# A change to a kernel

A Trainium2 kernel in raw Bass. Each change is traced through the code before it is run; then its result is given, and at the end why.

## The inputs

From the reference program:

~~~python
kernel_name = 'mk_vit_tower_d2_tok_img256_r4_b7e58d'
~~~

The reference program's inputs, by name, type and shape:

~~~text
x: float32 [8, 3, 128, 128]
L0_tok_Wp: float32 [768, 64]
L0_tok_bp: float32 [64]
L0_tok_W1: float32 [2, 64]
L0_tok_b1: float32 [64]
L0_tok_W2: float32 [64, 64]
L0_tok_b2: float32 [64]
L0_attn_gamma: float32 [64]
L0_attn_beta: float32 [64]
L0_attn_Wq: float32 [64, 256]
L0_attn_Wk: float32 [64, 256]
L0_attn_Wv: float32 [64, 256]
L0_attn_Wg: float32 [64, 256]
L0_attn_bg: float32 [256]
L0_attn_Wo: float32 [256, 64]
L0_attn_bo: float32 [64]
L0_ffn_Wr: float32 [64, 64]
L0_ffn_br: float32 [64]
L0_ffn_W1: float32 [64, 64, 128]
L0_ffn_b1: float32 [64, 128]
L0_ffn_W2: float32 [64, 128, 64]
L0_ffn_b2: float32 [64, 64]
L1_attn_W1: float32 [64, 64]
L1_attn_W2: float32 [64, 64]
L1_attn_bias: float32 [64]
L1_attn_memory_weights: float32 [41, 64]
L1_ffn_route_id: int32 [64]
L1_ffn_Wi: float32 [128, 64]
L1_ffn_bi: float32 [128]
L1_ffn_Wr: float32 [2, 16, 128, 128]
L1_ffn_br: float32 [2, 16, 128]
L1_ffn_Ws: float32 [2, 1, 128, 128]
L1_ffn_bs: float32 [2, 1, 128]
L1_ffn_Wo: float32 [64, 128]
L1_ffn_bo: float32 [64]
~~~

## The kernel

This version passes the check below. Parts that the changes do not touch are left out, as marked.

~~~python
from contextlib import ExitStack
import concourse.bass as bass
from concourse import mybir
F32 = mybir.dt.float32
F32R = mybir.dt.float32r
BF16 = mybir.dt.bfloat16
I32 = mybir.dt.int32
U32 = mybir.dt.uint32
ALU = mybir.AluOpType
ACT = mybir.ActivationFunctionType
AX = mybir.AxisListType
P = 128
B, CH, IMG, PATCH = 8, 3, 128, 16
NP = IMG // PATCH
T = NP * NP
N = B * T
J = N // P
TJ = T // J
D = 64
HEADS, HC = 8, 32
E, HID = 64, 128
TAPS = 40
PAIRS = TAPS // 2 + 1
NL, NE = 2, 16
EPS = 1e-5
SCALE = 1.0 / (HC ** 0.5) / (T ** 0.5)
POS = dict(grid=(3, N), pos_w1=(3, D))
EARLY = dict(ident=(P, P), fold=(P, D), pos_w2=(D + 2, D), gamma=(P, 1), beta=(P, 1),
             bg=(P, HEADS), expert_no=(P, E), off_head=(D, D), part_no=(P, 1), bo_row=(P, D))
LATE = dict(route=(P, T), wr=(D + 1, E), b1_t=(HID, E), b2e=(E, D), w2c=(P, D), mw_t=(P, PAIRS + 1), w1c=(D, D),
            bias_row=(P, D), wi_t=(D, HID), bi=(HID, 1), bs=(HID, NL), ws=(HID, NL * HID), br=(NE, NL * HID),
            wo2_t=(HID, D), bo2_row=(P, D))
KB = CH * PATCH * PATCH // P
Z_BANKS = (0, 2, 5, 7)
Y_BANKS = (3, 6, 4, 1)
QUAD = len(Z_BANKS)
RING = 6
LEAD = 4
# ... lines 39 to 55 stand in the diff
CHUNK = GROUPS // J
PITCH = 40
# ... lines 58 to 65 stand in the diff
            return ctx.enter_context(nc.sbuf_tensor(name, shape, dt))
        def sem(name):
            return ctx.enter_context(nc.semaphore(name))
        banks = ctx.enter_context(nc.psum_tensor("banks", [P, 8, 512], F32))
        bank = [banks[:, i, :] for i in range(8)]
        gates_dram = nc.dram_tensor("gates_dram", (E, N), F32, kind="Internal")
# ... lines 72 to 82 stand in the diff
        grid = part(pos_table, POS, "grid")
        pos_w1 = part(pos_table, POS, "pos_w1")
        pos_w2 = part(early, EARLY, "pos_w2")
        gamma = part(early, EARLY, "gamma")
        beta = part(early, EARLY, "beta")
# ... lines 88 to 91 left out
        bo_row = part(early, EARLY, "bo_row")
# ... lines 93 to 95 left out
        b2e = part(late, LATE, "b2e")
        w2c = part(late, LATE, "w2c")
# ... lines 98 to 108 stand in the diff
        patches = wide[:, 0:KB * N].rearrange("p (k n) -> p k n", k=KB)
        wp = sb("wp", [P, KB, D])
        zeros = sb("zeros", [P, N], BF16)
        pos_hid = sb("pos_hid", [D + 2, N])
        room = sb("room", [P, 5 * TJ * D])
        emb_half = room[:, 9 * N:10 * N]
        h0b = sb("h0b", [P, J, D])
        h1 = sb("h1", [P, J, D])
        h2b = sb("h2b", [P, J, D])
        h3b = sb("h3b", [P, J, D])
        h4 = sb("h4", [P, J, D])
        stats = sb("stats", [P, J, 6])
        mean_var = sb("mean_var", [P, J, 2])
        std = sb("std", [P, J])
        rstd = sb("rstd", [P, J])
        eps = sb("eps", [P, 2])
        table_turn = sb("table_turn", [P, 2])
        centred = sb("centred", [P, J, D])
        xn = sb("xn", [P, J, D])
        mn_t = sb("mn_t", [P, 2, P])
# ... lines 129 to 145 left out
        x2_one = sb("x2_one", [D + 1, N])
        x2_two = sb("x2_two", [P, N])
        w1_two = sb("w1_two", [P, E // 2, HID])
        hb = sb("hb", [HID, HELD, N])
        w2e = sb("w2e", [HID, E, D])
# ... lines 151 to 157 left out
        chosen = sb("chosen", [P, 2, J, E])
        comb = sb("comb", [P, J, E])
        gates_sb = room[:, 0:RING * N].rearrange("p (i n) -> p i n", i=RING)
        c_t = room[0:D, 9 * N:10 * N]
        prod = wide[:, 5 * N:7 * N].rearrange("p (i n) -> p i n", i=2)
        half = sb("half", [P, N])
        mw_rel = sb("mw_rel", [P, PAIRS])
# ... lines 165 to 176 stand in the diff
        spaced_two = sb("spaced_two", [HID, GROUPS * PITCH])
        spaced = (wide[:, 0:GROUPS * PITCH], spaced_two[:, :])
        w_own = sb("w_own", [HID, OWN, NL, HID])
        w_room = room[:, 6 * N:9 * N].rearrange("p (g l o) -> p g l o", l=NL, o=HID)
        w_qkvg_old = w_qkvg[:, :, :, :].rearrange("p m h d -> p (m h d)").rearrange("p (g l o) -> p g l o", l=NL, o=HID)
# ... lines 182 to 188 stand in the diff
        dma_routed_sp = [sem(f"dma_routed_sp{c}") for c in range(J)]
        dma_w1 = [sem(f"dma_w1_{k}") for k in range(4)]
        zeroed = sem("zeroed")
        pool_step = sem("pool_step")
        dve_step = sem("dve_step")
        pos_made = sem("pos_made")
# ... lines 195 to 206 stand in the diff
        vt_made = sem("vt_made")
        vt_act = sem("vt_act")
# ... lines 209 to 214 left out
        att_turned = sem("att_turned")
        att_t_ready = sem("att_t_ready")
        o_made = sem("o_made")
        o_gated = sem("o_gated")
        h1_made = sem("h1_made")
# ... lines 220 to 225 stand in the diff
        bias_kept = sem("bias_kept")
        logit_made = sem("logit_made")
        table_step = sem("table_step")
# ... lines 229 to 236 stand in the diff
        out_made = sem("out_made")
        prod_ready = sem("prod_ready")
        acc_ready = sem("acc_ready")
        logits_read = sem("logits_read")
        t3_made = sem("t3_made")
        x3_turned = sem("x3_turned")
# ... lines 243 to 248 stand in the diff
        conv_kept = sem("conv_kept")
# ... lines 250 to 258 stand in the diff
        h4_ready = sem("h4_ready")
        h_kept = sem("h_kept")
        h1_kept = sem("h1_kept")
# ... lines 262 to 266 left out
        def groups(l, first, count):
            return spaced[l][:, first * PITCH:(first + count) * PITCH].rearrange("p (g c) -> p g c", c=PITCH)[:, :, 0:NP]
        def window(l, g):
# ... lines 270 to 276 stand in the diff
            return sum(1 for k in DVE_RELUS if k < n)
        by_expert = I["wr_t"].rearrange("h (l e) o -> h l e o", l=NL)
# ... lines 279 to 315 left out
        def _(pool):
            steps = [0]
            def kept(ins):
                steps[0] += 1
                ins.then_inc(pool_step, 1)
                pool.wait_ge(pool_step, steps[0])
            filled = [0]
            def fill(tile, value):
                filled[0] += 1
                nc.gpsimd.memset(tile, value).then_inc(zeroed, 1)
                pool.wait_ge(zeroed, filled[0])
            fill(zeros[:, :], 0.0)
            fill(pos_hid[D:D + 2, :], 1.0)
            fill(eps[:, 0:1], EPS)
# ... lines 330 to 335 stand in the diff
            pool.wait_ge(c_kept, 1)
            kept(nc.gpsimd.tensor_tensor(mw_rel[:, :], mw_t[:, 0:PAIRS], mw_t[:, PAIRS:PAIRS + 1].to_broadcast([P, PAIRS]), ALU.subtract))
            kept(nc.gpsimd.tensor_tensor(wc[:, :, :], mw_rel[:, 0:PE_PAIRS].unsqueeze(2).to_broadcast([P, PE_PAIRS, D]),
                                         w2c.unsqueeze(1).to_broadcast([P, PE_PAIRS, D]), ALU.mult))
            kept(nc.gpsimd.tensor_copy(wc[0:D, 0, :], w1c))
# ... lines 341 to 347 stand in the diff
            pool.wait_ge(proj_made, 2 * 4)
            pool.wait_ge(o_made, 2)
            pool.wait_ge(h1_made, 1)
            for k, g in enumerate(range(OWN, GROUPS)):
                pool.wait_ge(prod_ready, min(LATE_PACE[0] + k * LATE_PACE[1] // LATE_PACE[2], E // 2 + 1))
                fetch_routed(pool, dma_routed, g)
        @block.scalar
        def _(act):
            A = nc.scalar.activation
            def root(n, scale, which):
                act.wait_ge(var_ready, J * (n + 1))
                A(std[:, :], mean_var[:, :, 1], ACT.Sqrt, bias=eps[:, which:which + 1], scale=scale).then_inc(std_ready, 1)
# ... lines 360 to 376 stand in the diff
                  bank[QKV_BANKS[2 * m]][:, :].rearrange("p (h l b) -> p h l b", h=4, b=B), ACT.Copy).then_inc(proj_act, 1)
            act.wait_ge(sm_bias_ready, 1)
# ... lines 379 to 400 stand in the diff
                if s == GATE_STEP:
                    act.wait_ge(gap_ready, 1)
                    A(gap_exp[:, :], gap[:, :], ACT.Exp).then_inc(gap_exp_ready, 1)
# ... lines 404 to 406 left out
                A(hb[:, s % HELD, :], bank[Z_BANKS[s % QUAD]][:, :], ACT.Relu, bias=b1_t[:, expert_of(s):expert_of(s) + 1]).then_inc(h_relu, 1)
            act.wait_ge(table_step, 3)
            load_table(ACT.Sqrt, 0)
            root(2, 1.0, 0)
# ... lines 411 to 433 stand in the diff
                  bank[HID_BANKS[c]][:, 0:P].rearrange("p (y b x) -> p y b x", b=B, x=NP), ACT.Relu,
                  bias=bs[:, NL - 1:NL]).then_inc(ffn_relu, 1)
        @block.vector
        def _(dve):
            V = nc.vector
            steps = [0]
            def count(ins):
                steps[0] += 1
                ins.then_inc(dve_step, 1)
            def settle():
                dve.wait_ge(dve_step, steps[0])
# ... lines 445 to 470 stand in the diff
                              bank[QKV_BANKS[2 * m + 1]][:, :].rearrange("p (h l b) -> p h l b", h=4, b=B)).then_inc(proj_dve, 1)
# ... lines 472 to 474 left out
            V.tensor_scalar(sm_bias[:, :], sm_max[:, :], -SCALE, None, ALU.mult).then_inc(sm_bias_ready, 1)
# ... lines 476 to 481 left out
            V.tensor_scalar(att_t[:, :], bank[ATT_BANK][:, D:2 * D], 0.5, None, ALU.mult).then_inc(att_t_ready, 1)
            dve.wait_ge(g_half, HEADS)
            for k in range(4):
                dve.wait_ge(o_made, k // 2 + 1)
                ls = slice(4 * k, 4 * k + 4)
# ... lines 487 to 498 stand in the diff
            settle()
            V.tensor_tensor(gap[:, :], top8[:, :, 1], top8[:, :, 0], ALU.subtract).then_inc(gap_ready, 1)
            for j in range(J):
                V.max_index(top_i[:, j, :], top8[:, j, :], bank[Y_BANKS[TURN_PAIR]][:, j * E:(j + 1) * E]).then_inc(logits_read, 1)
# ... lines 503 to 511 left out
            V.tensor_tensor(comb[:, :, :], chosen[:, 0, :, :], chosen[:, 1, :, :], ALU.add).then_inc(comb_ready, 1)
            dve.wait_ge(c_turned, 1)
# ... lines 514 to 520 stand in the diff
            for n in DVE_RELUS:
                dve.wait_ge(h_made, n // 2 + 1)
                if n >= HELD:
# ... lines 524 to 529 stand in the diff
                dve.wait_ge(dma_gates[u], (i // RING + 1) * 32)
                if i >= 2:
                    dve.wait_ge(acc_ready, i - 1)
                V.tensor_tensor(prod[:, i % 2, :], bank[Y_BANKS[i % QUAD]][:, :], gates_sb[:, u, :], ALU.mult).then_inc(prod_ready, 1)
# ... lines 534 to 555 stand in the diff
                rows, lag, r = P if i < PAIRS - 1 else D, 2 * i * B, i % 2
                sums = x_taps[0:rows, r, lag:N]
                if i < PE_PAIRS + 2:
                    V.tensor_scalar(sums, xp[0:rows, 0:N - lag], mw_rel[0:rows, i:i + 1], None, ALU.mult).then_inc(taps_ready, 1)
                else:
# ... lines 561 to 569 stand in the diff
                    dve.wait_ge(token_made, J * l + c + 1)
                    V.tensor_tensor(ffn_t[:, c, :], bank[TOKEN_BANKS[c]][:, 0:HID], bias_t[:, l, c, :], ALU.add).then_inc(token_kept, 1)
            for c in range(J):
                dve.wait_ge(t5_made, c + 1)
                V.tensor_tensor(h4[:, c, :], bank[TOKEN_BANKS[c]][:, 0:D], h3b[:, c, :], ALU.add).then_inc(h4_ready, 1)
        @block.tensor
        def _(pe):
            mm = nc.tensor.matmul
# ... lines 578 to 617 stand in the diff
                        last = mm(bank[banks_of[h // 4]][q * D:(q + 1) * D, (h % 4) * P:(h % 4 + 1) * P],
                                  w_qkvg[:, m, h, :], mn_t[:, q, :], start=True, stop=True)
                    if h % 4 == 3:
                        last.then_inc(proj_made, 1)
# ... lines 622 to 628 stand in the diff
            pe.wait_ge(proj_dve, 2)
            for l in range(TJ):
                last = mm(bank[ATT_BANK][0:D, 0:D], q4[:, l, :, :].rearrange("p h b -> p (h b)"),
# ... lines 632 to 648 left out
            for c in range(2):
# ... lines 650 to 654 left out
                for k in range(4):
                    for r in range(2):
                        dst = bank[O_BANKS[2 * c + r]][:, 0:4 * D].rearrange("p (h l b) -> p h l b", h=HEADS, b=B)[:, :, k, :]
# ... lines 658 to 665 stand in the diff
            pe.wait_ge(dma["wo"], 16 * J)
            pe.wait_ge(o_gated, 4)
            for h in range(HEADS):
                for j in range(J):
                    rows = slice(j * HC, (j + 1) * HC)
                    last = mm(bank[WO_BANK + j][:, 0:D], o4[rows, h, :, :].rearrange("p l b -> p (l b)"), wo_rows[rows, h, :],
# ... lines 672 to 683 stand in the diff
                    pe.wait_ge(h_relu_dve, relus_by_dve(n))
            def first_layer(q):
                for i in (2 * q, 2 * q + 1):
                    if i % 8 == 0:
                        pe.wait_ge(dma_w1[i // 8], 32)
                    if q >= 1:
                        hidden_ready(2 * i - QUAD + 2)
                    for r in range(2):
                        rows = slice(r * D, (r + 1) * D)
                        last = mm(bank[Z_BANKS[(2 * i + r) % QUAD]][:, :], w1_two[rows, i, :], x2_two[rows, :], start=True, stop=True)
                    last.then_inc(h_made, 1)
# ... lines 695 to 713 left out
            for j in range(J):
# ... lines 715 to 787 stand in the diff
                        pe.wait_ge(dma_routed[c], 16 * (CHUNK - by_sp))
                    if by_sp:
                        pe.wait_ge(dma_routed_sp[c], 16 * by_sp)
                for k in range(4):
                    for t in range(4):
                        g = CHUNK * c + 4 * t + k
                        last = mm(bank[TOKEN_BANKS[c]][32 * t:32 * t + 32, 0:HID], window(l, g), routed_weights(g)[:, l, :], start=(k == 0), stop=(k == 3))
# ... lines 795 to 805 stand in the diff
                    turn_back(n - 2)
# ... lines 807 to 816 stand in the diff
    import numpy as np
    wide = np.zeros((height, sum(c for _, c in names.values())), np.float32)
    at = 0
# ... lines 820 to 831 left out
    last = np.float32(NP - 1)
# ... lines 833 to 862 left out
    qkvg = np.zeros((2, D, 4, HEADS, 2, HC), np.float32)
# ... lines 864 to 866 left out
    wo = np.zeros((J, HC, HEADS, J, D), np.float32)
    for j in range(J):
        wo[j, :, :, j, :] = w["L0_attn_Wo"].reshape(HEADS, HC, D).transpose(1, 0, 2)
    patches = x.reshape(B, CH, NP, PATCH, NP, PATCH).transpose(1, 3, 5, 2, 4, 0).reshape(KB, P, N)
    return dict(
        pos=table(POS, c, 3), early=table(EARLY, c), late=table(LATE, c),
        patches=patches.transpose(1, 0, 2), wp=w["L0_tok_Wp"].reshape(KB, P, D).transpose(1, 0, 2),
        qkvg=qkvg.reshape(P, 4, HEADS, D), wo_diag=wo.reshape(P, HEADS, J * D),
# ... lines 875 to 892 left out
~~~

## The check

Each version is built for the chip and then run in the instruction-level simulator with its race detector on. The run must end, and the outputs must be finite and agree with the reference within bounds. A version can fail by a data race, a semaphore race, a deadlock, NaN or inf, wrong values, a read of memory that it has not written, or a refusal by the build. The simulator fills memory that was never written with NaN and refuses most reads of bytes that still belong to an earlier tile. The race detector takes semaphore waits and drains, with what follows from them, as order. Queue order serves between TensorE's matmuls and transposes, except in the row-tile case below; on another engine it does not order a compute instruction's write after an earlier compute instruction's read, whatever the distance. It also counts as data races, when nothing orders them, two engines on one PSUM bank and 32-partition quadrant, reads included; two matmuls from different row tiles of one tiling mode into one bank and quadrant; and two Pool instructions in which different Q7 cores both read or both write the same 16 partitions, the cores being counted from each operand's start partition. A wait on an engine's compute instruction covers its earlier compute instructions. Most reads of SBUF or PSUM bytes last written under another tensor's name are refused, padding included.

## Change 1, to the kernel above

~~~diff
--- before.py
+++ after.py
@@ -39,17 +39,21 @@
 HELD = QUAD * LEAD
 QUAD_AFTER = (5, 7, 10, 12, 15, 18, 20, 23, 25, 28)
 DVE_RELUS = (13, 15, 17, 19)
-SUM_BANK = Z_BANKS[0]
+SUM_BANKS = (0, 2)
 TURN_PAIR = 3
-PE_PAIRS = 11
+PE_PAIRS = 10
 HALVES = (slice(0, N // 2), slice(N // 2, N))
-X2_BANKS, X3_BANKS, X4_BANKS = (6, 7), (1, 4), (5, 6)
+EMB_BANKS, POS_BANK, X1_BANKS = (0, 1), 6, (6, 7)
+X2_BANKS, X3_BANKS, X4_BANKS = (6, 7), (4, 7), (4, 5)
 O_BANKS = (6, 7, 1, 0)
 QKV_BANKS = (0, 1, 6, 7, 4, 5)
 ATT_BANK = 3
 VT_BANKS = (4, 5)
 WO_BANK = 2
 BR_BANKS = (6, 7)
+TOK_BANKS, TAP_BANK, T4_BANKS = (2, 4), 3, (0, 2)
+B2_BANK = Y_BANKS[TURN_PAIR]
+WI_AT = sum(LATE[n][1] for n in list(LATE)[:list(LATE).index("wi_t")])
 TOKEN_BANKS = (1, 2, 3, 7)
 HID_BANKS = (4, 0, 5, 6)
 GROUPS = N // NP
@@ -58,8 +62,8 @@
 LATE_PACE = (3, 3, 2)
 OWN, POOL_FIRST = 43, 25
 GATE_STEP = 4
-WARM = dict(start=9, embedding=3, norm_0=9, turned_0=4, att_turned=1, norm_1=6,
-            turned_1=4, norm_2=1, turned_2=2, filter=1, norm_3=2, turned_3=1)
+WARM = dict(wait=6, patches=3, norm_0=6, turned_0=2, att_turned=1, norm_1=8,
+            turned_1=2, norm_2=2, turned_2=2, norm_3=2, turned_3=1)
 def build_tower(nc, I, out):
     with ExitStack() as ctx:
         def sb(name, shape, dt=F32):
@@ -72,11 +76,11 @@
         pos_table = sb("pos_table", [3, N + D])
         early = sb("early", [P, sum(c for _, c in EARLY.values())])
         late = sb("late", [P, sum(c for _, c in LATE.values())])
-        def part(tile, table, name):
+        def part(tile, table, name, height=None):
             at = 0
             for n, (rows, cols) in table.items():
                 if n == name:
-                    return tile[0:rows, at:at + cols]
+                    return tile[0:height or rows, at:at + cols]
                 at += cols
         ident = part(early, EARLY, "ident")
         fold = part(early, EARLY, "fold")
@@ -98,11 +102,11 @@
         mw_t = part(late, LATE, "mw_t")
         w1c = part(late, LATE, "w1c")
         bias_row = part(late, LATE, "bias_row")
-        wi_t = part(late, LATE, "wi_t")
+        wi_two = part(late, LATE, "wi_t", P)
         bi = part(late, LATE, "bi")
         bs = part(late, LATE, "bs")
         ws = part(late, LATE, "ws")
-        br = part(late, LATE, "br").rearrange("e (l o) -> e l o", l=NL)
+        br = part(late, LATE, "br", P).rearrange("e (l o) -> e l o", l=NL)
         wo2_t = part(late, LATE, "wo2_t")
         bo2_row = part(late, LATE, "bo2_row")
         wide = sb("wide", [P, 8 * N])
@@ -165,12 +169,14 @@
         wc = sb("wc", [P, PE_PAIRS, D])
         x_taps = prod
         w_total = sb("w_total", [D, D])
+        total_rep = chosen[0:D, 0, 0:2, :].rearrange("p j e -> p (j e)").rearrange("p (l b) -> p l b", b=B)
+        x_once = wide[0:D, 7 * N:8 * N].rearrange("p (b t) -> p b t", b=B)
         xp = sb("xp", [P, B + N])
         total = sb("total", [D, B])
         route_f = sb("route_f", [P, NP, B])
-        mask_t = sb("mask_t", [NE, N])
+        mask_t = sb("mask_t", [P, N])
         ws_t = sb("ws_t", [HID, NL, HID])
-        x4_t = room[0:D, 9 * N:10 * N]
+        x4_t = room[:, 9 * N:9 * N + N // 2]
         bias_t = room[:, 0:2 * N].rearrange("p (l c o) -> p l c o", l=NL, c=J)
         ffn_t = room[:, 2 * N:3 * N].rearrange("p (c o) -> p c o", c=J)
         ffn_out = room[:, 3 * N:4 * N]
@@ -182,7 +188,7 @@
         w_wo_old = wo_rows[:, :, :].rearrange("p h d -> p (h d)").rearrange("p (g l o) -> p g l o", l=NL, o=HID)
         w_mn_old = mn_t[:, :, :].unsqueeze(1)
         w_gexp_old = gexp[:, :, :, :].rearrange("p h l b -> p (h l b)").rearrange("p (g l o) -> p g l o", l=NL, o=HID)
-        dma = {n: sem("dma_" + n) for n in ("pos", "early", "late", "wp", "qkvg", "wo", "w2e", "gates_out", "out")}
+        dma = {n: sem("dma_" + n) for n in ("pos", "early", "late", "wp", "qkvg", "wo", "w2e", "wi", "gates_out", "out")}
         dma_x = [sem(f"dma_x{k}") for k in range(KB // 2)]
         dma_gates = [sem(f"dma_gates{u}") for u in range(RING)]
         dma_routed = [sem(f"dma_routed{c}") for c in range(J)]
@@ -195,12 +201,14 @@
         pos_relu = sem("pos_relu")
         emb_made = sem("emb_made")
         emb_kept = sem("emb_kept")
+        emb_kept_dve = sem("emb_kept_dve")
         tok_made = sem("tok_made")
         var_ready = sem("var_ready")
         std_ready = sem("std_ready")
         x_norm = sem("x_norm")
         x1_turned = sem("x1_turned")
         mn_a = sem("mn_a")
+        mn_dve = sem("mn_dve")
         proj_made = sem("proj_made")
         proj_act = sem("proj_act")
         score_made = sem("score_made")
@@ -220,6 +228,7 @@
         x2_turned = sem("x2_turned")
         x2_kept = sem("x2_kept")
         x2_copied = sem("x2_copied")
+        x2_copied_dve = sem("x2_copied_dve")
         ws_kept = sem("ws_kept")
         spaced_clear = sem("spaced_clear")
         bias_made = sem("bias_made")
@@ -229,8 +238,10 @@
         gap_ready = sem("gap_ready")
         gap_exp_ready = sem("gap_exp_ready")
         comb_ready = sem("comb_ready")
+        b2_made = sem("b2_made")
         c_turned = sem("c_turned")
         c_kept = sem("c_kept")
+        b2_kept = sem("b2_kept")
         h_made = sem("h_made")
         h_relu = sem("h_relu")
         h_relu_dve = sem("h_relu_dve")
@@ -243,6 +254,7 @@
         xp_top = sem("xp_top")
         xp_low = sem("xp_low")
         total_ready = sem("total_ready")
+        total_kept = sem("total_kept")
         wc_ready = sem("wc_ready")
         taps_ready = sem("taps_ready")
         conv_made = sem("conv_made")
@@ -250,9 +262,11 @@
         t4_made = sem("t4_made")
         x4_turned = sem("x4_turned")
         x4_kept = sem("x4_kept")
+        x4_kept_dve = sem("x4_kept_dve")
         mask_ready = sem("mask_ready")
         ffn_made = sem("ffn_made")
         ffn_relu = sem("ffn_relu")
+        ffn_relu_dve = sem("ffn_relu_dve")
         token_made = sem("token_made")
         token_kept = sem("token_kept")
         t5_made = sem("t5_made")
@@ -270,7 +284,12 @@
             first = g * PITCH - g % 4 * NP
             return spaced[l][:, first:first + 32]
         def over(first):
-            return banks[:, first:first + J, 0:D]
+            return banks[:, first:first + J, 0:D].rearrange("p (s j) d -> p s j d", s=2)
+        def pairs(two):
+            a, b = two
+            return banks[:, a:b + 1:b - a, 0:2 * D].rearrange("p s (j d) -> p s j d", d=D)
+        def by_two(tile):
+            return tile[:, :, :].rearrange("p (s j) d -> p s j d", s=2)
         def expert_of(n):
             return n % 2 * E // 2 + n // 2
         def relus_by_dve(n):
@@ -330,6 +349,7 @@
             fill(eps[:, 1:2], EPS * EPS)
             fill(x2_one[D:D + 1, :], 1.0)
             fill(xp[D:P, 0:B], 0.0)
+            fill(mask_t[:, :], 0.0)
             pool.wait_ge(dma["late"], 16)
             for g in range(POOL_FIRST):
                 fetch_routed(pool, dma_routed, g)
@@ -341,7 +361,7 @@
             nc.gpsimd.tensor_tensor(w_total[:, :], mw_t[0:D, PAIRS:PAIRS + 1].to_broadcast([D, D]), w2c[0:D],
                                     ALU.mult).then_inc(wc_ready, 1)
             pool.wait_ge(wc_ready, 1)
-            pool.wait_ge(emb_made, 1)
+            pool.wait_ge(emb_made, 2)
             for l in range(NL):
                 nc.gpsimd.memset(spaced[l], 0.0).then_inc(spaced_clear, 1)
             pool.wait_ge(spaced_clear, NL)
@@ -360,17 +380,17 @@
             def load_table(func, k):
                 A(table_turn[:, k:k + 1], eps[:, 0:1], func).then_inc(table_step, 1)
             act.dma_start(pos_table[:, :], I["pos"]).then_inc(dma["pos"], 16)
-            act.wait_ge(zeroed, 6)
+            act.wait_ge(zeroed, 4)
             load_table(ACT.Sqrt, 0)
             act.wait_ge(pos_made, 1)
-            A(pos_hid[0:D, :], bank[3][0:D, :], ACT.Relu).then_inc(pos_relu, 1)
+            A(pos_hid[0:D, :].rearrange("p (t b) -> p t b", b=B), bank[POS_BANK][0:D, 0:T].unsqueeze(2).to_broadcast([D, T, B]),
+              ACT.Relu).then_inc(pos_relu, 1)
             act.wait_ge(emb_made, 1)
-            for cols in HALVES:
-                A(emb_half[:, cols], bank[0][:, cols], ACT.Copy).then_inc(emb_kept, 1)
+            A(emb_half[:, HALVES[0]], bank[EMB_BANKS[0]][:, HALVES[0]], ACT.Copy).then_inc(emb_kept, 1)
             root(0, 1.0 + EPS, 1)
             load_table(ACT.Exp, 1)
             act.wait_ge(x1_turned, 1)
-            A(mn_t[:, :, :].rearrange("p q n -> p (q n)"), bank[ATT_BANK][:, 0:2 * P], ACT.Identity, bias=beta, scale=gamma).then_inc(mn_a, 1)
+            A(mn_t[:, 0, :], bank[X1_BANKS[0]][:, 0:P], ACT.Identity, bias=beta, scale=gamma).then_inc(mn_a, 1)
             for m, dst in enumerate((q4, k4, v4)):
                 act.wait_ge(proj_made, 1 + 2 * m)
                 A(dst[:, :, 0:4, :].rearrange("p l h b -> p h l b"),
@@ -379,22 +399,20 @@
             A(sm_exp[:, :], sm[:, :], ACT.Exp, bias=sm_bias[:, 0:1], scale=SCALE, accum_out=sm_sum[:, 0:1]).then_inc(sm_exp_ready, 1)
             act.wait_ge(vt_made, 1)
             A(vt[:, 0:4, :].rearrange("p l c -> p (l c)"), bank[VT_BANKS[0]][:, :], ACT.Copy).then_inc(vt_act, 1)
-            act.wait_ge(x_norm, 1)
+            act.wait_ge(x_norm, 2)
             for h in range(HEADS):
                 act.wait_ge(proj_made, 7 + h // 4)
                 A(gexp[:, h, :, :].rearrange("p l b -> p (l b)"), bank[O_BANKS[2 + h // 4]][:, (h % 4) * P:(h % 4 + 1) * P], ACT.Tanh,
                   bias=half_bg[:, h:h + 1], scale=0.5).then_inc(g_half, 1)
             act.wait_ge(table_step, 1)
             load_table(ACT.Sqrt, 0)
+            act.wait_ge(dma["late"], 16)
+            act.dma_start(wi_two[D:P, :], I["late"][0:D, WI_AT:WI_AT + HID]).then_inc(dma["wi"], 16)
             root(1, 1.0, 0)
             act.wait_ge(table_step, 2)
             load_table(ACT.Exp, 1)
-            act.wait_ge(x_norm, 2)
-            A(h1[:, :, :], over(WO_BANK), ACT.Copy).then_inc(h1_kept, 1)
-            for k, cols in enumerate(HALVES):
-                act.wait_ge(x2_turned, k + 1)
-                A(x2_two[:, cols], bank[X2_BANKS[k]][:, HALVES[0]], ACT.Copy).then_inc(x2_copied, 1)
-            act.wait_ge(dma["late"], 16)
+            act.wait_ge(x2_turned, 2)
+            A(x2_two[:, HALVES[1]], bank[X2_BANKS[1]][:, HALVES[0]], ACT.Copy).then_inc(x2_copied, 1)
             for s in range(E):
                 if s in DVE_RELUS:
                     continue
@@ -411,23 +429,31 @@
             for k, cols in enumerate(HALVES):
                 act.wait_ge(x3_turned, k + 1)
                 A(xp[0:D, cols], bank[X3_BANKS[k]][0:D, HALVES[0]], ACT.Copy).then_inc(xp_top, 1)
-            for l in range(NL):
+            act.wait_ge(xp_top, 2)
+            for b in range(B):
+                A(x_once[:, b, :], xp[0:D, b:N:B], ACT.Copy, accum_out=total[:, b:b + 1]).then_inc(total_ready, 1)
+            act.wait_ge(total_ready, B)
+            A(total_rep[:, :, :], total[:, :].unsqueeze(1).to_broadcast([D, TJ, B]), ACT.Copy).then_inc(total_kept, 1)
+            def keep_bias(l):
                 act.wait_ge(bias_made, l + 1)
                 A(bias_t[:, l, :, :].rearrange("p c o -> p (c o)"), bank[BR_BANKS[l]][:, :], ACT.Copy).then_inc(bias_kept, 1)
+            keep_bias(0)
             act.wait_ge(conv_made, 1)
             for cols in HALVES:
-                A(half[:, cols], bank[2][:, cols], ACT.Copy).then_inc(conv_kept, 1)
+                A(half[:, cols], bank[TAP_BANK][:, cols], ACT.Copy).then_inc(conv_kept, 1)
             root(3, 1.0, 0)
-            for k, cols in enumerate(HALVES):
-                act.wait_ge(x4_turned, k + 1)
-                A(x4_t[:, cols].rearrange("p (y b x) -> p y b x", b=B, x=NP),
-                  bank[X4_BANKS[k]][0:D, HALVES[0]].rearrange("p (y x b) -> p y b x", b=B, x=NP), ACT.Copy).then_inc(x4_kept, 1)
+            keep_bias(1)
+            act.wait_ge(x4_turned, 1)
+            A(x4_t[:, 0:P].rearrange("p (y b x) -> p y b x", b=B, x=NP),
+              bank[X4_BANKS[0]][:, P:2 * P].rearrange("p (y x b) -> p y b x", b=B, x=NP), ACT.Copy).then_inc(x4_kept, 1)
             act.wait_ge(spaced_clear, NL)
-            for l in range(NL):
-                for c in range(J):
-                    act.wait_ge(ffn_made, J * l + c + 1)
-                    A(groups(l, CHUNK * c, CHUNK), bank[HID_BANKS[c]][:, 0:P].rearrange("p (g x) -> p g x", x=NP), ACT.Relu,
-                      bias=bi[:, 0:1] if l == 0 else bs[:, l - 1:l]).then_inc(ffn_relu, 1)
+            for n in range(NL * J):
+                l, c = n // J, n % J
+                if l == 0 and c % 2 == 1:
+                    continue
+                act.wait_ge(ffn_made, n + 1)
+                A(groups(l, CHUNK * c, CHUNK), bank[HID_BANKS[c]][:, 0:P].rearrange("p (g x) -> p g x", x=NP), ACT.Relu,
+                  bias=bi[:, 0:1] if l == 0 else bs[:, l - 1:l]).then_inc(ffn_relu, 1)
             for c in range(J):
                 act.wait_ge(ffn_made, J * NL + c + 1)
                 A(ffn_out[:, c * P:(c + 1) * P].rearrange("p (y x b) -> p y b x", b=B, x=NP),
@@ -445,26 +471,31 @@
             def kept(ins):
                 count(ins)
                 settle()
-            def res(b):
-                return bank[b][:, 0:J * D].rearrange("p (j d) -> p j d", j=J)
             def keep(n, src, bias, dst):
-                V.tensor_tensor(dst[:, :, :], src, bias.unsqueeze(1).to_broadcast([P, J, D]), ALU.add).then_inc(h_kept, 1)
-            def layer_norm(n, src, dst):
+                V.tensor_tensor(by_two(dst), src, bias.unsqueeze(1).unsqueeze(1).to_broadcast([P, 2, 2, D]), ALU.add).then_inc(h_kept, 1)
+            def layer_norm(n, src, made, steps_of):
                 for j in range(J):
-                    count(V.bn_stats(stats[:, j, :], src[:, j, :]))
+                    if j % 2 == 0:
+                        dve.wait_ge(made, steps_of[j // 2])
+                    count(V.bn_stats(stats[:, j, :], src[:, j // 2, j % 2, :]))
                 settle()
                 for j in range(J):
                     V.bn_aggr(mean_var[:, j, :], stats[:, j, :]).then_inc(var_ready, 1)
                 dve.wait_ge(var_ready, J * (n + 1))
-                kept(V.tensor_tensor(centred[:, :, :], src, mean_var[:, :, 0:1].to_broadcast([P, J, D]), ALU.subtract))
+                kept(V.tensor_tensor(by_two(centred), src, by_two(mean_var)[:, :, :, 0:1].to_broadcast([P, 2, 2, D]), ALU.subtract))
                 dve.wait_ge(std_ready, n + 1)
                 kept(V.reciprocal(rstd[:, :], std[:, :]))
-                V.tensor_tensor(dst, centred[:, :, :], rstd[:, :].unsqueeze(2).to_broadcast([P, J, D]), ALU.mult).then_inc(x_norm, 1)
+                for s in range(2):
+                    js = slice(2 * s, 2 * s + 2)
+                    V.tensor_tensor(xn[:, js, :], centred[:, js, :], rstd[:, js].unsqueeze(2).to_broadcast([P, 2, D]), ALU.mult).then_inc(x_norm, 1)
             dve.wait_ge(dma["early"], 16)
             kept(V.tensor_scalar(half_bg[:, :], bg, 0.5, None, ALU.mult))
-            dve.wait_ge(tok_made, 1)
-            layer_norm(0, res(2), xn[:, :, :])
-            keep(0, res(2), bo_row, h0b)
+            dve.wait_ge(emb_made, 2)
+            V.tensor_copy(emb_half[:, HALVES[1]], bank[EMB_BANKS[1]][:, HALVES[0]]).then_inc(emb_kept_dve, 1)
+            layer_norm(0, pairs(TOK_BANKS), tok_made, (1, 2))
+            keep(0, pairs(TOK_BANKS), bo_row, h0b)
+            dve.wait_ge(x1_turned, 2)
+            V.tensor_scalar(mn_t[:, 1, :], bank[X1_BANKS[1]][:, 0:P], gamma, beta, ALU.mult, ALU.add).then_inc(mn_dve, 1)
             for m, dst in enumerate((q4, k4, v4)):
                 dve.wait_ge(proj_made, 2 + 2 * m)
                 V.tensor_copy(dst[:, :, 4:8, :].rearrange("p l h b -> p h l b"),
@@ -487,12 +518,15 @@
                 V.scalar_tensor_tensor(o4[:, :, ls, :].rearrange("p h l b -> p h (l b)"), gexp[:, :, ls, :].rearrange("p h l b -> p h (l b)"),
                                        1.0, bank[O_BANKS[k]][:, 0:4 * D].rearrange("p (h c) -> p h c", h=HEADS), ALU.add,
                                        ALU.mult).then_inc(o_gated, 1)
-            dve.wait_ge(h1_made, 1)
-            dve.wait_ge(x1_turned, 1)
-            layer_norm(1, over(WO_BANK), xn[:, :, :])
-            for k, cols in enumerate(HALVES):
-                dve.wait_ge(x2_copied, k + 1)
-                V.tensor_copy(x2_one[0:D, cols], x2_two[0:D, cols]).then_inc(x2_kept, 1)
+            dve.wait_ge(x1_turned, 2)
+            layer_norm(1, over(WO_BANK), h1_made, (1, 1))
+            V.tensor_copy(by_two(h1), over(WO_BANK)).then_inc(h1_kept, 1)
+            dve.wait_ge(x2_turned, 1)
+            V.tensor_copy(x2_two[:, HALVES[0]], bank[X2_BANKS[0]][:, HALVES[0]]).then_inc(x2_copied_dve, 1)
+            dve.wait_ge(x2_copied_dve, 1)
+            V.tensor_copy(x2_one[0:D, HALVES[0]], x2_two[0:D, HALVES[0]]).then_inc(x2_kept, 1)
+            dve.wait_ge(x2_copied, 1)
+            V.tensor_copy(x2_one[0:D, HALVES[1]], x2_two[0:D, HALVES[1]]).then_inc(x2_kept, 1)
             dve.wait_ge(logit_made, 1)
             for j in range(J):
                 count(V.max(top8[:, j, :], bank[Y_BANKS[TURN_PAIR]][:, j * E:(j + 1) * E]))
@@ -514,7 +548,8 @@
             V.tensor_copy(c_t[:, :], bank[Y_BANKS[TURN_PAIR]][0:D, :]).then_inc(c_kept, 1)
             dve.wait_ge(dma["late"], 16)
             kept(V.tensor_copy(route_f[:, :, :], route.rearrange("p (b y) -> p y b", b=B)))
-            V.tensor_scalar(mask_t[:, :].rearrange("p (y b x) -> p y b x", b=B, x=NP),
+            dve.wait_ge(zeroed, 7)
+            V.tensor_scalar(mask_t[0:NE, :].rearrange("p (y b x) -> p y b x", b=B, x=NP),
                             route_f[0:NE, :, :].unsqueeze(3).to_broadcast([NE, NP, B, NP]), part_no, None, ALU.is_equal).then_inc(mask_ready, 1)
             V.tensor_tensor(ws_t[:, :, :], ws.rearrange("p (l o) -> p l o", l=NL), ident.unsqueeze(1).to_broadcast([P, NL, P]),
                             ALU.add).then_inc(ws_kept, 1)
@@ -524,6 +559,10 @@
                     dve.wait_ge(out_made, (n - HELD) // 2 + 1)
                 V.tensor_scalar(hb[:, n % HELD, :], bank[Z_BANKS[n % QUAD]][:, :], b1_t[:, expert_of(n):expert_of(n) + 1], 0.0, ALU.add,
                                 ALU.max).then_inc(h_relu_dve, 1)
+                if n == DVE_RELUS[1]:
+                    dve.wait_ge(b2_made, 1)
+                    V.tensor_tensor(h1[:, :, :].rearrange("p j d -> p (j d)"), h1[:, :, :].rearrange("p j d -> p (j d)"),
+                                    bank[B2_BANK][:, 0:J * D], ALU.add).then_inc(b2_kept, 1)
             for i in range(E // 2 - 1):
                 u = i % RING
                 dve.wait_ge(out_made, i + 1)
@@ -534,22 +573,24 @@
                 dve.wait_ge(prod_ready, i + 1)
                 if i == 0:
                     V.tensor_copy(half[:, :], prod[:, 0, :]).then_inc(acc_ready, 1)
+                elif i < E // 2 - 2:
+                    dve.wait_ge(acc_ready, i)
+                    V.tensor_tensor(half[:, :], half[:, :], prod[:, i % 2, :], ALU.add).then_inc(acc_ready, 1)
                 else:
                     dve.wait_ge(acc_ready, i)
-                    V.tensor_tensor(half[:, :], half[:, :], prod[:, i % 2, :], ALU.add).then_inc(acc_ready, 1)
+                    for cols in HALVES:
+                        V.tensor_tensor(half[:, cols], half[:, cols], prod[:, i % 2, cols], ALU.add).then_inc(acc_ready, 1)
             i, u = E // 2 - 1, (E // 2 - 1) % RING
             dve.wait_ge(out_made, i + 1)
             dve.wait_ge(dma_gates[u], (i // RING + 1) * 32)
             for cols in HALVES:
                 V.tensor_tensor(prod[:, 1, cols], bank[Y_BANKS[i % QUAD]][:, cols], gates_sb[:, u, cols], ALU.mult).then_inc(prod_ready, 1)
-            dve.wait_ge(t3_made, 1)
-            layer_norm(2, res(SUM_BANK), xn[:, :, :])
-            keep(2, res(SUM_BANK), bias_row, h2b)
+            layer_norm(2, pairs(SUM_BANKS), t3_made, (1, 2))
+            keep(2, pairs(SUM_BANKS), bias_row, h2b)
             for k in range(2):
                 dve.wait_ge(x3_turned, k + 1)
                 V.tensor_copy(xp[D:P, B + k * N // 2:B + (k + 1) * N // 2], bank[X3_BANKS[k]][D:P, HALVES[0]]).then_inc(xp_low, 1)
             dve.wait_ge(xp_top, 2)
-            V.tensor_reduce(total[:, :], xp[0:D, 0:N].rearrange("p (t b) -> p b t", b=B), AX.X, ALU.add).then_inc(total_ready, 1)
             dve.wait_ge(wc_ready, 1)
             dve.wait_ge(xp_low, 2)
             for i in range(PE_PAIRS, PAIRS):
@@ -561,9 +602,16 @@
                     dve.wait_ge(taps_ready, i - PE_PAIRS - 1)
                     V.scalar_tensor_tensor(sums, xp[0:rows, 0:N - lag], mw_rel[0:rows, i:i + 1], sums, ALU.mult,
                                            ALU.add).then_inc(taps_ready, 1)
-            dve.wait_ge(t4_made, 1)
-            layer_norm(3, res(3), xn[:, :, :])
-            keep(3, res(3), bo2_row, h3b)
+            layer_norm(3, pairs(T4_BANKS), t4_made, (1, 2))
+            keep(3, pairs(T4_BANKS), bo2_row, h3b)
+            dve.wait_ge(x4_turned, 2)
+            V.tensor_copy(x4_t[:, P:2 * P].rearrange("p (y b x) -> p y b x", b=B, x=NP),
+                          bank[X4_BANKS[1]][:, P:2 * P].rearrange("p (y x b) -> p y b x", b=B, x=NP)).then_inc(x4_kept_dve, 1)
+            dve.wait_ge(spaced_clear, NL)
+            for c in (1, 3):
+                dve.wait_ge(ffn_made, c + 1)
+                V.tensor_scalar(groups(0, CHUNK * c, CHUNK), bank[HID_BANKS[c]][:, 0:P].rearrange("p (g x) -> p g x", x=NP), bi[:, 0:1], 0.0,
+                                ALU.add, ALU.max).then_inc(ffn_relu_dve, 1)
             dve.wait_ge(bias_kept, NL)
             for l in range(NL):
                 for c in range(J):
@@ -578,40 +626,46 @@
             def keep_warm(n, b=5):
                 for _ in range(n):
                     mm(bank[b][:, :], zeros[:, 0:P], zeros[:, :], start=True, stop=True)
-            def turn(banks, made, copies):
+            def turn(n, banks, made, copies):
                 for j in range(J):
+                    if j % 2 == 0:
+                        pe.wait_ge(x_norm, 2 * n + j // 2 + 1)
                     for r in range(copies):
                         last = mm(bank[banks[j // 2]][r * D:(r + 1) * D, j % 2 * P:(j % 2 + 1) * P], xn[:, j, :], ident, start=True, stop=True)
                     if j % 2 == 1:
                         last.then_inc(made, 1)
             pe.wait_ge(zeroed, 1)
-            keep_warm(WARM["start"])
+            keep_warm(WARM["wait"])
+            pe.wait_ge(dma["pos"], 16)
+            mm(bank[POS_BANK][0:D, 0:T], pos_w1, grid.rearrange("p (t b) -> p t b", b=B)[:, :, 0], start=True, stop=True).then_inc(pos_made, 1)
+            keep_warm(WARM["patches"])
             pe.wait_ge(dma["wp"], 16)
-            for k in range(KB):
-                if k == 2:
-                    pe.wait_ge(dma["pos"], 16)
-                    mm(bank[3][0:D, :], pos_w1, grid, start=True, stop=True).then_inc(pos_made, 1)
-                if k % 2 == 0:
-                    pe.wait_ge(dma_x[k // 2], 16)
-                r = k % 2
-                last = mm(bank[0][r * D:(r + 1) * D, :], wp[:, k, :], patches[:, k, :], start=(k < 2), stop=(k >= KB - 2))
-            last.then_inc(emb_made, 1)
+            for k in range(0, KB, 2):
+                pe.wait_ge(dma_x[k // 2], 16)
+                for c, cols in enumerate(HALVES):
+                    for r in range(2):
+                        last = mm(bank[EMB_BANKS[c]][r * D:(r + 1) * D, HALVES[0]], wp[:, k + r, :], patches[:, k + r, cols],
+                                  start=(k == 0), stop=(k == KB - 2))
+                    if k == KB - 2:
+                        last.then_inc(emb_made, 1)
             pe.wait_ge(dma["early"], 16)
             pe.wait_ge(pos_relu, 1)
-            pe.wait_ge(zeroed, 2)
-            keep_warm(WARM["embedding"])
+            pe.wait_ge(zeroed, 7)
             for j in range(J):
-                if j % 2 == 0:
-                    pe.wait_ge(emb_kept, j // 2 + 1)
-                dst = bank[2][:, j * D:(j + 1) * D]
+                dst = bank[TOK_BANKS[j // 2]][:, j % 2 * D:(j % 2 + 1) * D]
                 mm(dst, pos_hid[:, j * P:(j + 1) * P], pos_w2, start=True, stop=False)
+                if j == 0:
+                    pe.wait_ge(emb_kept, 1)
+                elif j == 2:
+                    pe.wait_ge(emb_kept_dve, 1)
                 last = mm(dst, emb_half[:, j * P:(j + 1) * P], fold, start=False, stop=True)
-            last.then_inc(tok_made, 1)
+                if j % 2 == 1:
+                    last.then_inc(tok_made, 1)
             keep_warm(WARM["norm_0"])
-            pe.wait_ge(x_norm, 1)
             for q in range(2):
-                last = nc.tensor.transpose(bank[ATT_BANK][:, q * P:(q + 1) * P], xn[:, 2 * q:2 * q + 2, :].rearrange("p r d -> p (r d)"), ident)
-            last.then_inc(x1_turned, 1)
+                pe.wait_ge(x_norm, q + 1)
+                nc.tensor.transpose(bank[X1_BANKS[q]][:, 0:P], xn[:, 2 * q:2 * q + 2, :].rearrange("p r d -> p (r d)"),
+                                    ident).then_inc(x1_turned, 1)
             def project(m, banks_of):
                 for h in range(HEADS):
                     for q in range(2):
@@ -622,7 +676,9 @@
             keep_warm(WARM["turned_0"], 0)
             pe.wait_ge(dma["qkvg"], 16)
             pe.wait_ge(mn_a, 1)
+            pe.wait_ge(mn_dve, 1)
             project(0, QKV_BANKS[0:2])
+            pe.wait_ge(h_kept, 1)
             project(1, QKV_BANKS[2:4])
             project(2, QKV_BANKS[4:6])
             pe.wait_ge(proj_act, 2)
@@ -658,8 +714,9 @@
                         last = mm(dst, vt[r * D:(r + 1) * D, 4 * c + k, :], att_t[r * D:(r + 1) * D, :].rearrange("p (h b) -> p h b", b=B),
                                   start=True, stop=True)
                 last.then_inc(o_made, 1)
-            def open_with(dst, kept_h):
-                mm(bank[dst][:, 0:J * D], ident, kept_h[:, :, :].rearrange("p j d -> p (j d)"), start=True, stop=False)
+            def open_with(two, kept_h):
+                for s in range(2):
+                    mm(bank[two[s]][:, 0:2 * D], ident, kept_h[:, 2 * s:2 * s + 2, :].rearrange("p j d -> p (j d)"), start=True, stop=False)
             pe.wait_ge(h_kept, 1)
             for j in range(J):
                 mm(bank[WO_BANK + j][:, 0:D], ident, h0b[:, j, :], start=True, stop=False)
@@ -672,12 +729,12 @@
                               start=False, stop=(h == HEADS - 1))
             last.then_inc(h1_made, 1)
             keep_warm(WARM["norm_1"], 1)
-            pe.wait_ge(x_norm, 2)
-            turn(X2_BANKS, x2_turned, 2)
+            turn(1, X2_BANKS, x2_turned, 2)
             pe.wait_ge(dma["late"], 16)
             keep_warm(WARM["turned_1"], 1)
             pe.wait_ge(h1_kept, 1)
-            pe.wait_ge(x2_copied, 2)
+            pe.wait_ge(x2_copied_dve, 1)
+            pe.wait_ge(x2_copied, 1)
             def hidden_ready(n):
                 pe.wait_ge(h_relu, n - relus_by_dve(n))
                 if relus_by_dve(n):
@@ -715,73 +772,89 @@
                 last = nc.tensor.transpose(bank[Y_BANKS[TURN_PAIR]][0:D, j * P:(j + 1) * P], comb[:, j, :], ident)
             last.then_inc(c_turned, 1)
             second_layer(2)
+            first_layer(3)
             pe.wait_ge(c_kept, 1)
+            for j in range(J):
+                last = mm(bank[B2_BANK][:, j * D:(j + 1) * D], c_t[:, j * P:(j + 1) * P], b2e, start=True, stop=True)
+            last.then_inc(b2_made, 1)
+            first_layer(4)
+            first_layer(5)
+            pe.wait_ge(b2_kept, 1)
             second_layer(3)
-            for q in range(3, LEAD + 2):
-                first_layer(q)
             for i in range(4, E // 2):
                 second_layer(i)
                 if i in QUAD_AFTER:
                     first_layer(LEAD + 2 + QUAD_AFTER.index(i))
             hidden_ready(E)
-            open_with(SUM_BANK, h1)
-            for j in range(J):
-                mm(bank[SUM_BANK][:, j * D:(j + 1) * D], c_t[:, j * P:(j + 1) * P], b2e, start=False, stop=False)
-            def fold_rows(dst, src, last_part, made=None, halves=None, before=0):
+            pe.wait_ge(b2_kept, 1)
+            open_with(SUM_BANKS, h1)
+            def fold_rows(two, src, halves, counts, made=None):
                 for j in range(J):
-                    if halves is not None and j % 2 == 0:
-                        pe.wait_ge(halves, before + j // 2 + 1)
-                    last = mm(bank[dst][:, j * D:(j + 1) * D], src[:, j * P:(j + 1) * P], fold, start=False, stop=last_part and j == J - 1)
-                if last_part:
-                    last.then_inc(made, 1)
-            pe.wait_ge(acc_ready, E // 2 - 1)
-            fold_rows(SUM_BANK, half, False)
-            fold_rows(SUM_BANK, prod[:, 1, :], True, t3_made, prod_ready, E // 2 - 1)
-            pe.wait_ge(mask_ready, 1)
-            for l in range(NL):
+                    if j % 2 == 0:
+                        pe.wait_ge(halves, counts[j // 2])
+                    last = mm(bank[two[j // 2]][:, j % 2 * D:(j % 2 + 1) * D], src[:, j * P:(j + 1) * P], fold, start=False, stop=made is not None and j % 2 == 1)
+                    if made is not None and j % 2 == 1:
+                        last.then_inc(made, 1)
+            def bias_rows(l):
                 for c in range(J):
                     last = mm(bank[BR_BANKS[l]][:, c * P:(c + 1) * P], mask_t[:, c * P:(c + 1) * P], br[:, l, :], start=True, stop=True)
                 last.then_inc(bias_made, 1)
+            fold_rows(SUM_BANKS, half, acc_ready, (E // 2 - 1, E // 2))
+            fold_rows(SUM_BANKS, prod[:, 1, :], prod_ready, (E // 2, E // 2 + 1), t3_made)
+            pe.wait_ge(mask_ready, 1)
+            bias_rows(0)
             keep_warm(WARM["norm_2"])
-            pe.wait_ge(x_norm, 3)
-            turn(X3_BANKS, x3_turned, 2)
+            turn(2, X3_BANKS, x3_turned, 2)
             keep_warm(WARM["turned_2"])
             pe.wait_ge(wc_ready, 1)
             pe.wait_ge(xp_top, 2)
             pe.wait_ge(xp_low, 2)
+            pe.wait_ge(h_kept, 2)
             for i in range(PE_PAIRS):
                 r, lag = i % 2, 2 * i * B
                 if i == 1:
-                    pe.wait_ge(total_ready, 1)
-                    mm(bank[2][D:P, :].rearrange("p (t b) -> p t b", b=B), w_total[:, :],
-                       total[:, :].unsqueeze(1).to_broadcast([D, T, B]), start=True, stop=False)
-                mm(bank[2][r * D:(r + 1) * D, lag:N], wc[:, i, :], xp[:, 0:N - lag], start=(i == 0), stop=False)
+                    mm(bank[TAP_BANK][D:P, 0:lag], zeros[:, 0:D], zeros[:, 0:lag], start=True, stop=False)
+                mm(bank[TAP_BANK][r * D:(r + 1) * D, lag:N], wc[:, i, :], xp[:, 0:N - lag], start=(i == 0), stop=False)
             pe.wait_ge(taps_ready, PAIRS - PE_PAIRS)
             for i in (PE_PAIRS, PE_PAIRS + 1):
                 r, lag = i % 2, 2 * i * B
-                last = mm(bank[2][r * D:(r + 1) * D, lag:N], w2c, x_taps[:, r, lag:N], start=False, stop=True)
+                last = mm(bank[TAP_BANK][r * D:(r + 1) * D, lag:N], w2c, x_taps[:, r, lag:N], start=False, stop=True)
             last.then_inc(conv_made, 1)
-            pe.wait_ge(h_kept, 2)
-            open_with(3, h2b)
-            keep_warm(WARM["filter"])
-            fold_rows(3, half, True, t4_made, conv_kept)
-            keep_warm(WARM["norm_3"], 2)
-            pe.wait_ge(x_norm, 4)
-            turn(X4_BANKS, x4_turned, 1)
-            keep_warm(WARM["turned_3"], 2)
-            for c in range(J):
-                if c % 2 == 0:
-                    pe.wait_ge(x4_kept, c // 2 + 1)
-                mm(bank[HID_BANKS[c]][:, 0:P], wi_t, x4_t[:, c * P:(c + 1) * P], start=True, stop=True).then_inc(ffn_made, 1)
+            open_with(T4_BANKS, h2b)
+            pe.wait_ge(total_kept, 1)
+            for s in range(2):
+                mm(bank[T4_BANKS[s]][:, 0:2 * D], total_rep[:, :, :].rearrange("p l b -> p (l b)"), w_total[:, :].unsqueeze(1).to_broadcast([D, 2, D]),
+                   start=False, stop=False)
+            fold_rows(T4_BANKS, half, conv_kept, (1, 2), t4_made)
+            bias_rows(1)
+            keep_warm(WARM["norm_3"], TAP_BANK)
+            pe.wait_ge(dma["wi"], 16)
+            for s in range(2):
+                pe.wait_ge(x_norm, 2 * 3 + s + 1)
+                for r in range(2):
+                    last = mm(bank[X4_BANKS[s]][r * D:(r + 1) * D, P:2 * P], xn[:, 2 * s + r, :], ident, start=True, stop=True)
+                last.then_inc(x4_turned, 1)
+            keep_warm(WARM["turned_3"], TAP_BANK)
+            pe.wait_ge(h_kept, 3)
+            for s in range(2):
+                pe.wait_ge(x4_kept if s == 0 else x4_kept_dve, 1)
+                for r in range(2):
+                    mm(bank[HID_BANKS[2 * s + r]][:, 0:P], wi_two[r * D:(r + 1) * D, :], x4_t[r * D:(r + 1) * D, s * P:(s + 1) * P],
+                       start=True, stop=True).then_inc(ffn_made, 1)
             def turn_back(n):
                 c = n % J
                 pe.wait_ge(token_kept, n + 1)
                 mm(bank[HID_BANKS[c]][:, 0:P], ffn_t[:, c, :], ident, start=False, stop=True).then_inc(ffn_made, 1)
             pe.wait_ge(ws_kept, 1)
-            pe.wait_ge(h_kept, 3)
+            def relu_ready(n):
+                l, c = n // J, n % J
+                if l == 0 and c % 2 == 1:
+                    pe.wait_ge(ffn_relu_dve, c // 2 + 1)
+                else:
+                    pe.wait_ge(ffn_relu, c // 2 + 1 if l == 0 else n - J // 2 + 1)
             def by_group(n):
                 l, c = n // J, n % J
-                pe.wait_ge(ffn_relu, n + 1)
+                relu_ready(n)
                 if l == 0:
                     by_sp = sum(1 for g in range(POOL_FIRST, OWN) if g // CHUNK == c)
                     if by_sp < CHUNK:
@@ -795,11 +868,12 @@
                 last.then_inc(token_made, 1)
             def shared(n):
                 l, c = n // J, n % J
+                relu_ready(n)
                 mm(bank[HID_BANKS[c]][:, 0:P], ws_t[:, l, :], groups(l, CHUNK * c, CHUNK), start=True, stop=False)
             def project_out(c):
-                pe.wait_ge(ffn_relu, NL * J + c + 1)
+                pe.wait_ge(ffn_relu, NL * J - J // 2 + c + 1)
                 mm(bank[TOKEN_BANKS[c]][:, 0:D], ffn_out[:, c * P:(c + 1) * P], wo2_t, start=True, stop=True).then_inc(t5_made, 1)
-            for n in range(0, NL * J, 2):
+            for n in range(0, NL * J - 2, 2):
                 by_group(n)
                 by_group(n + 1)
                 if n >= 2:
@@ -807,10 +881,17 @@
                     turn_back(n - 1)
                 shared(n)
                 shared(n + 1)
-            turn_back(NL * J - 2)
+            n = NL * J - 2
+            by_group(n)
+            turn_back(n - 2)
+            turn_back(n - 1)
+            shared(n)
+            shared(n + 1)
+            by_group(n + 1)
+            turn_back(n)
             project_out(0)
             project_out(1)
-            turn_back(NL * J - 1)
+            turn_back(n + 1)
             project_out(2)
             project_out(3)
 def table(names, rows, height=P):
~~~

### Trace

**Step 1. The diff, hunk by hunk.**
- Constants: SUM_BANKS (0,2), PE_PAIRS 10, EMB_BANKS (0,1), POS_BANK 6, X1 (6,7), X3 (4,7), X4 (4,5), TOK (2,4), TAP 3, T4 (0,2), B2_BANK = Y_BANKS[3] = 1, WI_AT.
- Views: `wi_two` and `br` reach 128 rows; `total_rep` lies in `chosen`; `x_once` is wide 7N:8N; `mask_t` has 128 rows; `x4_t` is room 9N:9N+256.
- Semaphores: wi, emb_kept_dve, mn_dve, x2_copied_dve, b2_made, b2_kept, total_kept, x4_kept_dve, ffn_relu_dve.
- Pool: a seventh fill; `emb_made` 2.
- ACT: position broadcast, half copies, wi DMA, per-image totals, split bias copies, even-chunk ReLUs.
- DVE: two-bank norms, `x_norm` twice per norm, other half copies, h1 copy and b2 add, split final accumulate, odd-chunk ReLUs.
- PE: two-bank embedding, token, sum and filter outputs; b2 early; total multiplied straight into T4; FFN input in two row halves; new tail order.

**Step 2. Fills and tables.** Fills run zeros, pos_hid, eps0, eps1, x2_one, xp, mask_t, giving `zeroed` 1 to 7. ACT's wait at 4 covers both eps columns. DVE waits 7 before writing `mask_t[0:NE]`, so the write over Pool's memset is ordered. Rows 16:128 of `br` are the table's np.zeros. Are `wi_two[D:P]` bytes ordered? ACT waits `dma["late"]` 16, then starts the DMA; PE waits `dma["wi"]` 16.

**Step 3. Embedding.** N=512, T=64, J=4, KB=6. `pos_w1` by 64 grid columns lands in bank 6 and ACT expands it to 64×8. For k=0,2,4 each half accumulates in its own bank, with r=0 and r=1 in different quadrants; start occurs at k=0 only. `emb_made` reaches 1 for bank 0 and 2 for bank 1. ACT copies the first, DVE the second. PE waits `emb_kept` at j=0 and `emb_kept_dve` at j=2. DVE does its copy before waiting on `tok_made`, so no cycle. Pool clears wide 0:2560 only after `emb_made` 2, when all patch reads are complete.

**Step 4. Norm 0 and projection.** `banks[:, 2:5:2, 0:128]` is banks 2 and 4. DVE reads bank 2 after `tok_made` 1 while PE fills bank 4: disjoint. The operands have three free dimensions, unit broadcasts included. project(0) writes banks 0,1, whose readers signalled through emb_kept and emb_kept_dve. project(1) writes 6,7 after `mn_a` and `mn_dve`. project(2) writes 4, and `pe.wait_ge(h_kept, 1)` covers keep(0)'s read.

**Step 5. x_norm counts and reuse of xn.** Two increments per norm: PE waits 1,2; 3,4; 5,6; 7,8. Can norm 1 overwrite xn early? DVE waits `x1_turned` 2. Norm 2: DVE has waited `x2_copied` 1, and ACT did that copy after `x2_turned` 2. Norm 3: `x3_turned` 2. These chains also cover `centred` and `rstd`, since PE's turns waited on both x_norm increments.

**Step 6. h1 and x2.** DVE copies h1 from banks 2 to 5, and PE waits `h1_kept` before the Z banks. X2 bank 6 is read by DVE and 7 by ACT; PE waits for both copies. The later in-place h1 add needs the earlier write complete: `b2_made` comes from PE after its `h1_kept` wait.

**Step 7. b2 against the pipeline.** E=64. DVE's n=13 needs `h_made` 7 and n=15 needs 8, both from first_layer(3), ahead of b2. PE's b2 waits `c_kept`, which DVE gives before its ReLUs. first_layer(4), i=8 and 9, waits hidden 14 and 16, which include DVE's 13 and 15; both precede the b2 wait. first_layer(5), i=10 and 11, needs hidden 18 and 20. Their held slots need `out_made` 1 and 2; the first two second-layer calls stand in left-out lines, but the printed sequence resumes at `second_layer(2)`. DVE's n=17 follows the b2 add, whose `b2_made` precedes first_layer(4). No cycle appears. second_layer(3) reuses bank 1 after `b2_kept`.

**Step 8. Accumulate.** i=0..29 give `acc_ready` 30; i=30 gives 31 and 32. PE waits 31,32. `prod_ready` is 31 after i=30, then 32,33; PE waits 32,33. prod[:,1] was last read by accumulate 29, seen by the wait on 30. Is the later x_taps write over prod[:,0] ordered after accumulate 30's read? DVE's `t3_made` wait comes from PE, which waited `acc_ready` 32. Ordered.

**Step 9. Filter.** Bank 6 takes bias_rows(0) after all prod reads. X3 banks 4,7 are free then. At i=1, lag=16: the zero matmul starts quadrants 2,3 and writes columns 0:16, so the tap at 16:512 overwrites clear bits and i=3 accumulates. The Trainium skill's PSUM page says a start clears the written quadrants' bits across the bank; i=0's quadrants 0,1 are untouched. DVE taps i=10..20: i=12 waits `taps_ready` 1, which is tap 10, same r. PE consumes i=10,11 after 11 taps, with matching r.

**Step 10. Total.** `chosen[0:64,0,0:2,:]` is 128 columns, giving [64,16,8] with TJ=16. x_once takes 64 strided tokens per image; totals reach 8. The product total_repᵀ·w_total adds the old folded constant straight to each token, same orientation. The output is flat while rhs is [64,2,64]; `shared` already pairs a flat output with a 3-D groups operand. Are row tiles at risk in banks 0 and 2? This K=64 matmul uses rows 0:63; the earlier rows-64 matmul into bank 2 was closed by `hidden_ready(E)`, and bank 0's later rows-64 matmul follows x_norm 8. Whether left-out lines give wide 7N:8N another tenant is not visible; nothing printed does.

**Step 11. FFN input.** bias_rows(1) into bank 7 follows PE's xp_top and xp_low waits. ACT's order is bias 0, conv, root 3, bias 1, x4; PE makes t4 then bias 1, so no cycle. Both row halves write distinct banks: 4 and 0, then 5 and 6. Their prior readers are closed: 4 by x4_kept, 0 by h_kept 3, 5 by x4_kept_dve, 6 by x4_kept covering ACT's earlier bias copy. x4_t rows r·64, columns s·128 hold tile 2s+r, matching the matmul.

**Step 12. FFN counts.** ACT: c=0→1, c=2→2, n=4..7→3..6, final 7..10. relu_ready gives n−1 for n≥4 and project_out gives 7+c. DVE's c=1,3 wait ffn_made 2,4. In the tail, by_group(6) needs ffn_made 7 from turn_back(2), issued in trip n=4. shared(7) needs ffn_relu 6 from turn_back(3). project_out(0) needs ffn_made 9 from turn_back(4). by_group(7) reuses bank 7 after token_kept 4, and DVE rewrites ffn_t[3] only after token_made 8, issued behind turn_back(3).

**Step 13. Weighing.** No fault followed from any printed line. The riskiest access is the b2 result in bank 1 inside the expert pipeline, closed by `c_kept` before and `b2_kept` after. Residual risk lies in x_once's region and the four-dimensional PSUM operands. The forecast is a pass.

Verdict before the run: it passes the check (chance of passing: 80 in 100).

### Result

The version passed the check. It also gave the right result on a Trainium2 chip.

## Why change 1 passed

A near version failed with a data race:

~~~text
RaceCondition: Single-core race (core 0)
READ(x2_one) without proper synchronization with prior op WRITE(x2_one) which is Pool instruction #9, but this READ is only synchronized with Pool instructions through #8.
Prior Instruction I-431 :  PL Memset wait:S[zeroed]>=4 out=[dt.float32@x2_one_set+32768:[[512, 1], [1, 512]]] mode=Const constant=1065353216  update:S[zeroed]++1
Current Instruction I-2090 :  PE Matmult wait:S[x2_kept]>=2 out=[dt.float32@banks_set+512:[[4096, 128], [1, 64]]] in=[dt.float32@late_set+64:[[1241, 65], [1, 64]], dt.float32@x2_one_set:[[512, 65], [1, 128]]] start_tensor_calc=True stop_tensor_calc=True tile_size=(128, 128) tile_position=(0, 0) 
~~~

From that version to this one (the hunks that bear on the fault; 8 others are left out):

~~~diff
--- before.py
+++ after.py
@@ -651,5 +651,5 @@
             pe.wait_ge(dma["early"], 16)
             pe.wait_ge(pos_relu, 1)
-            pe.wait_ge(zeroed, 2)
+            pe.wait_ge(zeroed, 7)
             for j in range(J):
                 dst = bank[TOK_BANKS[j // 2]][:, j % 2 * D:(j % 2 + 1) * D]
~~~

The place most easily broken is row `D` of `x2_one`, written only by Pool's `fill(x2_one[D:D + 1, :], 1.0)`, the fifth fill. In the kernel before the change, ACT waited `zeroed` 6, and PE inherited that order through ACT's later increments such as `pos_relu`. The change lowers ACT's wait to 4, which covers fills 1 to 4 only.

The near version kept `pe.wait_ge(zeroed, 2)`. Its message names I-431, a memset that waited `S[zeroed]>=4` and so is fill five, against PE Matmult I-2090, which reads 65 rows of `x2_one` after `x2_kept` 2. PE was ordered only through Pool #8. `x2_kept` orders DVE's copies into rows `0:D`, not Pool's row, and DVE's own `dve.wait_ge(zeroed, 7)` comes later, after the logits.

This version has `pe.wait_ge(zeroed, 7)` ahead of the token matmuls, so all seven fills precede every later PE read. The deciding rule is the check's: waits, with what follows from them, make order, and elapsed time does not. The other lines that differ have no message of their own; whether each alone would fail is not run. This version also gave the right result on the chip.

The trace in hindsight. The overall forecast held, but the deciding line was never closed: step 2 counted `zeroed` 1 to 7 and gave ACT's wait as covering "both eps columns", without asking who now orders fill five, `x2_one`, for PE, and it never cited `pe.wait_ge(zeroed, 7)`. Step 13 named the b2 result in bank 1 as the riskiest access instead.

Recounts agree: `acc_ready` 32 and `prod_ready` 33 in step 8, eleven taps in step 9, and `ffn_relu` 7 to 10 for the final layer in step 12. Steps 7 and 10 leaned on left-out lines, for the first second-layer calls and for other tenants of wide 7N:8N. The pass settles those doubts and step 13's PSUM operands for this version.

To carry over. When a change lowers one engine's wait on a shared fill counter, list every fill above the new count and find, for each engine that reads it, a wait that still covers it, including constant rows beside data rows ordered by another semaphore.
